# A change to a kernel

A Trainium2 kernel in raw Bass for eight cores. Each change is traced through the code before it is run; then its result is given, and at the end why.

## The inputs

From the reference program:

~~~python
kernel_name = 'mk_prb_d1_jaxref_1024_2ffdf8'
def setup_inputs(seed: int = 0):
    np.random.seed(seed)
    _w = jnp.asarray
    def _L0_attn_setup():
        import jax, jax.numpy as jnp
        import numpy as np
        D_MODEL = 1024
        D_STATE = 128
        D_CONV = 4
        EXPAND = 2
        HEADDIM = 64
        D_INNER = EXPAND * D_MODEL
        NHEADS = D_INNER // HEADDIM
        CONV_DIM = D_INNER + 2 * D_STATE
        D_IN_PROJ = 2 * D_INNER + 2 * D_STATE + NHEADS
        EPS = 1e-05
        B, L = (2, 4096)
        key = jax.random.key(seed)
        ks = jax.random.split(key, 8)
        return {'x': jax.random.normal(ks[0], (B, L, D_MODEL), dtype=jnp.float32), 'in_proj_w': jax.random.normal(ks[1], (D_MODEL, D_IN_PROJ), dtype=jnp.float32) * 0.02, 'conv_w': jax.random.normal(ks[2], (D_CONV, CONV_DIM), dtype=jnp.float32) * 0.2, 'conv_b': jnp.zeros((CONV_DIM,), dtype=jnp.float32), 'norm_w': jnp.ones((D_INNER,), dtype=jnp.float32), 'out_proj_w': jax.random.normal(ks[3], (D_INNER, D_MODEL), dtype=jnp.float32) * 0.02, 'dt_bias': jax.random.normal(ks[4], (NHEADS,), dtype=jnp.float32) * 0.1, 'A_log': jax.random.normal(ks[5], (NHEADS,), dtype=jnp.float32) * 0.1, 'D': jnp.ones((NHEADS,), dtype=jnp.float32)}
    _L0_attn_in = _L0_attn_setup()
    def _L0_ffn_setup():
        import jax, jax.numpy as jnp
        import numpy as np
        NUM_EXPERTS = 8
        TOP_K = 2
        N_EMBD = 1024
        B, T = (4, 2048)
        key = jax.random.key(seed)
        k_x, k_g, k_e = jax.random.split(key, 3)
        x = jax.random.normal(k_x, (B, T, N_EMBD), dtype=jnp.float32)
        scale = 1.0 / np.sqrt(N_EMBD)
        gate_w = jax.random.uniform(k_g, (NUM_EXPERTS, N_EMBD), dtype=jnp.float32, minval=-scale, maxval=scale)
        expert_w = jax.random.uniform(k_e, (NUM_EXPERTS, N_EMBD, N_EMBD), dtype=jnp.float32, minval=-scale, maxval=scale)
        return {'x': x, 'gate_w': gate_w, 'expert_w': expert_w}
    _L0_ffn_in = _L0_ffn_setup()
    _d = {
        "L0_attn_x": _L0_attn_in["x"],
        "L0_attn_in_proj_w": _L0_attn_in["in_proj_w"],
        "L0_attn_conv_w": _L0_attn_in["conv_w"],
        "L0_attn_conv_b": _L0_attn_in["conv_b"],
        "L0_attn_norm_w": _L0_attn_in["norm_w"],
        "L0_attn_out_proj_w": _L0_attn_in["out_proj_w"],
        "L0_attn_dt_bias": _L0_attn_in["dt_bias"],
        "L0_attn_A_log": _L0_attn_in["A_log"],
        "L0_attn_D": _L0_attn_in["D"],
        "L0_ffn_gate_w": _L0_ffn_in["gate_w"],
        "L0_ffn_expert_w": _L0_ffn_in["expert_w"],
    }
    _x0 = _d["L0_attn_x"]
    _d["L0_attn_x"] = jax.random.normal(jax.random.fold_in(jax.random.key(seed), 1), (8, 2048, 1024), dtype=_x0.dtype)
    del _x0
    return _d
~~~

## The kernel

This version passes the check below. Parts that the changes do not touch are left out, as marked.

~~~python
import numpy as np
import ml_dtypes
import concourse.bass as bass
import concourse.mybir as mybir
from concourse.bass_utils import run_bass_kernel_spmd
from contextlib import ExitStack
F32 = mybir.dt.float32
BF16 = mybir.dt.bfloat16
U32 = mybir.dt.uint32
I32 = mybir.dt.int32
BF = ml_dtypes.bfloat16
AF = mybir.ActivationFunctionType
ALU = mybir.AluOpType
AX = mybir.AxisListType
L = 2048
D = 1024
DI = 2048
NH = 32
HP = 64
NCH = 16
NK = 8
NE = 8
NSLOT = 39
# ... lines 24 to 29 stand in the diff
C_CB = 72
C_NW = 90
C_DTB = 106
C_ALOG = 138
# ... lines 34 to 45 left out
B_ID = 0
B_LTS = 128
B_ONE = 256
B_MLE = 384
B_IOT = 512
B_END = 640
def unit(n):
    if n < 16:
# ... lines 54 to 60 stand in the diff
        self.of = {}
    def add(self, key):
        self.of[key] = self.n
        self.n += 1
def transpose_uses():
    r = Ring()
    for c in range(8):
        r.add(("xn", c))
# ... lines 69 to 74 stand in the diff
        if n == 12:
# ... lines 76 to 83 stand in the diff
def build_nc():
    nc = bass.Bass("TRN2", target_bir_lowering=False,
                   dynamic_dma_scratch_size=2048)
    d = {}
    def di(name, shape, dt):
        d[name] = nc.dram_tensor(name, shape, dt, kind="ExternalInput").ap()
    di("x", [L, D], F32)
    di("wx", [18, 128, NK * 128], F32)
    di("wz", [4, 128, NK * 512], F32)
    di("wdg", [128, NK * 40], F32)
    di("wo", [16, 128, D], F32)
    di("we", [NE, 128, NK * D], F32)
    di("cf", [128, C_END], F32)
    di("cb", [128, B_END], BF16)
# ... lines 98 to 104 stand in the diff
        E = top.enter_context
        def sem(name):
            return E(nc.semaphore(name))
        cf_ld = sem("cf_ld")
        id_ld = sem("id_ld")
        cb_ld = sem("cb_ld")
        wdg_ld = sem("wdg_ld")
# ... lines 112 to 116 left out
        rstd = sem("rstd")
        nbias = sem("nbias")
        xn_act = sem("xn_act")
# ... lines 120 to 125 stand in the diff
        halo = sem("halo")
        xb_ev = sem("xb_ev")
# ... lines 128 to 135 stand in the diff
        a_neg = sem("a_neg")
        dt_abs = sem("dt_abs")
        dt_sp = sem("dt_sp")
# ... lines 139 to 165 left out
        sx_ld = [sem("sx_ld%d" % i) for i in range(3)]
# ... lines 167 to 189 left out
        def at(name, cols, dt, off):
            return nc.alloc_sbuf_tensor_at(name, [128, cols], dt, offset=off)
# ... lines 192 to 195 left out
        CB = at("CB", B_END, BF16, o)
        o += B_END * 2
        WDG = at("WDG", NK * 40, BF16, o)
        o += NK * 40 * 2
# ... lines 200 to 203 left out
        WST = at("WST", 512, BF16, o)
# ... lines 205 to 231 left out
        HALO = at("HALO", 19 * 4, BF16, o)
        o += 192
        BFM = at("BFM", L, BF16, o)
        o += L * 2
        CFM = at("CFM", L, BF16, o)
        o += L * 2
        BGO = o
        BTM = at("BTM", L, BF16, BGO)
        GT = at("GT", L, BF16, BGO + L * 2)
        SXF = [at("SXF%d" % i, D, BF16, BGO + i * 2048) for i in range(3)]
        ZST = [at("ZST%d" % i, 512, BF16, BGO + 6144 + i * 1024)
               for i in range(2)]
        o += L * 4
        XNO = o
        XN = at("XN", NK * L, BF16, XNO)
        WOUT = at("WOUT", 16 * D, BF16, XNO)
        o += NK * L * 2
        WEO = o
        WE = [at("WE%d" % k, NE * D, BF16, WEO + k * NE * D * 2)
              for k in range(NK)]
        o += NE * NK * D * 2
# ... lines 253 to 256 left out
        WT = [at("WT%d" % i, NK * 128, BF16, room(i, 4)) for i in range(8)]
# ... lines 258 to 297 left out
        HOTP = [at("HOTP%d" % i, D, BF16, room(3, 5 + i)) for i in range(2)]
        HOTV = [at("HOTV%d" % i, 8 * 200, BF16, room(1 + i, 5))
                for i in range(2)]
# ... lines 301 to 307 stand in the diff
        p += 16384
        XB = [at("XB%d" % i, 1028, BF16, p + i * 2080) for i in range(2)]
        XTT = [at("XTT%d" % i, D, BF16, p + i * 2080) for i in range(2)]
# ... lines 311 to 321 left out
        SXO = [WZO + 8192, WZO + 12288]
        w = WEO
        def rooms(name, n, cols, dt, first=()):
            nonlocal w
            size = cols * (4 if dt == F32 else 2)
            made = []
            for i in range(n):
                if i < len(first):
                    made.append(at("%s%d" % (name, i), cols, dt, first[i]))
                else:
                    made.append(at("%s%d" % (name, i), cols, dt, w))
                    w += size
            return made
        SX = rooms("SX", 3, DI, BF16, SXO)
        SZ = rooms("SZ", 3, DI, BF16)
        DTX = rooms("DTX", 2, DI, BF16, [WZO, XSTO])
        XD = rooms("XD", 2, DI, BF16, [WZO + 4096])
        XC = rooms("XC", NXC, D, F32)
        U = rooms("U", NXC, D, BF16)
# ... lines 341 to 348 stand in the diff
        PA = E(nc.psum_tensor([128, 2048], F32))
        PT = E(nc.psum_tensor([128, 1024], F32))
        PZ = E(nc.psum_tensor([128, 1024], F32))
        PTB = PT[:].bitcast(BF16)
        ident = CB[:, B_ID:B_ID + 128]
        def v3(ap, a):
            return ap.rearrange("p (a b) -> p a b", a=a)
# ... lines 356 to 359 left out
        def tpb(key, bf=False):
            b = tp.of[key] % 2
            if bf:
                return PTB[:, b * 1024:(b + 1) * 1024]
# ... lines 364 to 379 stand in the diff
        tp_order = list(tp.of)
        def tp_wait(e, key):
            n = tp.of[key]
            if n >= 2:
                event, count = read_out(tp_order[n - 2])
                e.wait_ge(event, count)
        def wt_of(ft):
            return ft % 8, ft // 8 + 1
        def z_bank(u):
            return u % 2 if u >= 6 else 0
        def silu_out(n):
            ft, half = unit(n)
            if ft == 0:
# ... lines 393 to 399 stand in the diff
                            ).then_inc(x_ld[c], 16)
# ... lines 401 to 418 stand in the diff
                if c < 8:
                    e.wait_ge(xn_act, c + 1)
                elif c % 2:
# ... lines 422 to 432 left out
            e.dma_start(out=CB[:, 128:], in_=d["cb"][:, 128:]
                        ).then_inc(cb_ld, 16)
            for c in range(8, NCH):
# ... lines 436 to 446 stand in the diff
            for u in range(z_after(NXU - 1), NZU):
                store_z(u)
            def out_weights(kt):
# ... lines 450 to 460 left out
            def chunk_x(c):
                b = c % 3
                if c == 2:
# ... lines 464 to 472 stand in the diff
                    e.wait_ge(e_mm, NSLOT)
                if c >= 3:
                    e.wait_ge(gate, c - 2)
# ... lines 476 to 487 left out
            def last_out():
                c = NCH - 1
                b = c % NXC
                for j in range(2):
                    sl = slice(j * 512, j * 512 + 512)
                    e.wait_ge(fin, NCH + j)
# ... lines 494 to 501 stand in the diff
                if s == 24:
                    chunk_x(0)
                    chunk_x(1)
# ... lines 505 to 524 left out
        def prog_gpsimd(e):
            def proj_weights(ft):
                b, nth = wt_of(ft)
                if nth == 2:
                    e.wait_ge(xh_mm, 8 + b + 1)
                if nth == 3:
                    e.wait_ge(xh_mm, 16 + 2 * b + 2)
                e.dma_start(out=WT[b][:], in_=d["wx"][ft]
                            ).then_inc(wt_ld[b], 16)
            def z_weights(blk):
                if blk >= 2:
                    e.wait_ge(z_mm, 16 * (blk - 1))
                e.dma_start(out=WZ[blk % 2][:], in_=d["wz"][blk]
                            ).then_inc(wz_ld[blk % 2], 16)
# ... lines 539 to 542 left out
            def expert(i):
                for k in range(NK):
                    expert_row(i, k)
            def rstd_of(c):
                e.wait_ge(ln_st, c + 1)
                e.tensor_scalar(RSTD[:, c:c + 1], MV[:, 2 * c + 1:2 * c + 2],
                                EPS, None, ALU.add).then_inc(rstd, 1)
# ... lines 550 to 556 left out
                                ).then_inc(nbias, 1)
            def slot_in(s):
                if s == 0:
# ... lines 560 to 566 stand in the diff
                    out=XST[s % 3][:], out_offset=None, in_=xnd,
# ... lines 568 to 589 stand in the diff
                shift_of(c + 1)
# ... lines 591 to 598 stand in the diff
                    proj_weights(n - 1)
                if n == 10:
                    z_weights(1)
                if n == 17:
                    z_weights(2)
                if n == 18 or n == 20:
                    proj_weights(7 + n // 2)
                if n == 25:
                    z_weights(3)
# ... lines 608 to 612 left out
                if n == 20:
                    e.wait_ge(xn_tr, NCH)
# ... lines 615 to 643 left out
            def add_second(c):
                b = c % NXC
                e.wait_ge(y1_ld[b], 16 * (c // NXC + 1))
                e.indirect_dma_start(
# ... lines 648 to 650 left out
                    compute_op=ALU.add).then_inc(y2_add[b], 16)
# ... lines 652 to 654 left out
            for c in range(NCH):
                e.wait_ge(ssq, c + 1)
                e.tensor_scalar(RMS[:, c:c + 1], SS[:, c:c + 1], EPS, None,
                                ALU.add).then_inc(ms_eps, 1)
# ... lines 659 to 665 left out
        def prog_tensor(e):
            def xn_transpose(c):
# ... lines 668 to 675 left out
                tp_wait(e, ("xn", c))
                dst = tpb(("xn", c), True)
                for k in range(NK):
                    li = e.transpose(dst[:, k * 128:(k + 1) * 128],
# ... lines 680 to 686 stand in the diff
                    e.wait_ge(dl_ev, 1)
                dst = PZ[:, 512 + (c % 8) * 40:552 + (c % 8) * 40]
                for k in range(NK):
                    li = e.matmul(dst, XN[:, k * L + c * 128:
                                          k * L + (c + 1) * 128],
# ... lines 692 to 711 stand in the diff
                            WT[b][:, k * 128:(k + 1) * 128],
# ... lines 713 to 719 stand in the diff
                if 1 <= u <= 6:
                    e.wait_ge(z_ev, u)
                if u == 7:
# ... lines 723 to 726 left out
                for k in range(NK):
                    li = e.matmul(
                        PZ[:, b * 512:(b + 1) * 512],
                        XN[:, k * L + c * 128:k * L + (c + 1) * 128],
# ... lines 731 to 736 stand in the diff
                e.matmul(tpb(("seg", 0)), CF[:, C_MSEG:C_MSEG + 128], DTA[:],
                         start=True, stop=True).then_inc(seg_mm, 1)
                tp_wait(e, ("seg", 1))
                dst = tpb(("seg", 1))
                e.matmul(dst[:, 0:480], CF[:, C_MAFT:C_MAFT + 128],
                         DTA[:, 0:480], start=True, stop=False)
                e.matmul(dst[:, 0:480], CF[:, C_MMID:C_MMID + 128],
                         DTA[:, 32:512], start=False, stop=True
                         ).then_inc(seg_mm, 1)
            def ranks():
                e.wait_ge(cb_ld, 16)
                e.wait_ge(sel, 1)
                tp_wait(e, ("rank", 0))
                dst = tpb(("rank", 0))
                e.matmul(dst[:, 0:128], CB[:, B_LTS:B_LTS + 128], MSUM[:],
                         start=True, stop=False)
                for c in range(NCH - 1):
                    m = NCH - 1 - c
                    e.matmul(v3(dst[:, (c + 1) * 8:128], m),
# ... lines 756 to 758 left out
                for c in range(NCH):
                    li = e.matmul(dst[:, 128:136], CB[:, B_ONE:B_ONE + 128],
                                  MSUM[:, c * 8:(c + 1) * 8],
                                  start=(c == 0), stop=(c == NCH - 1))
                li.then_inc(rank_mm, 1)
            def slot_ids(g):
                if g == 0:
                    tp_wait(e, ("ids", 0))
                dst = tpb(("ids", 0))[:, 0:200]
                e.wait_ge(hot, g + 1)
                for i in range(8):
                    li = e.matmul(dst, HOTP[g % 2][:, i * 128:(i + 1) * 128],
                                  HOTV[g % 2][:, i * 200:(i + 1) * 200],
                                  start=(g == 0 and i == 0),
                                  stop=(g == 3 and i == 7))
                li.then_inc(ids_mm, 1)
            for c in range(8):
# ... lines 776 to 788 stand in the diff
                    segments()
                if n == 12:
                    ranks()
                if 15 <= n < 19:
                    slot_ids(n - 15)
            def products(q4):
                tp_wait(e, ("g", q4))
                dst = tpb(("g", q4))
                for j in range(4):
                    c = 4 * q4 + j
                    li = e.matmul(dst[:, j * 128:(j + 1) * 128],
                                  BFM[:, c * 128:(c + 1) * 128],
# ... lines 801 to 806 stand in the diff
                dst = tpb(("slot", s), True)
                for k in range(NK):
                    li = e.transpose(dst[:, k * 128:(k + 1) * 128],
                                     XST[s % 3][:, k * 128:(k + 1) * 128],
                                     ident)
                li.then_inc(st_tr, 1)
            def slot_expert(s):
                if s == 0:
                    e.wait_ge(we_ld, 16 * NK * NE)
                if s < 2:
                    e.wait_ge(acc0, NXU - 1 + s)
# ... lines 818 to 824 left out
                held = e.get_value_cache()
                for k in range(NK):
                    for j in range(2):
                        li = e.matmul(
# ... lines 829 to 832 left out
                            start=(k == 0), stop=(k == NK - 1))
                        e.free_register(held.lookup(
                            (first + j * 512) * 2 + (WEO + k * 16384)).val)
                e.free_register(held.lookup(first * 2).val)
                e.free_register(held.lookup(first + 512).val)
                e.free_register(held.lookup((first + 512) * 2).val)
                e.free_register(reg)
                li.then_inc(e_mm, 1)
            def p_half(c, h):
# ... lines 842 to 848 stand in the diff
                    e.wait_ge(s_new, 2 * c + h)
                dst = PZ if c == 0 else PA
                for j in range(2):
                    if c > 0:
                        o_ = j * 512
                        e.matmul(dst[:, j * 512:(j + 1) * 512], ident,
                                 S[c % 2][h][:, o_:o_ + 512],
                                 start=True, stop=False)
                for j in range(2):
                    o_ = h * 1024 + j * 512
                    li = e.matmul(dst[:, j * 512:(j + 1) * 512],
                                  BTM[:, c * 128:(c + 1) * 128],
                                  DTX[c % 2][:, o_:o_ + 512],
                                  start=(c == 0), stop=True)
                li.then_inc(p_mm, 1)
            def y_half(c, h):
# ... lines 865 to 875 left out
                dst = PZ[:] if c == 0 else PA[:, 1024:2048]
                for j in range(2):
                    if c > 0:
                        o_ = j * 512
                        e.matmul(dst[:, j * 512:(j + 1) * 512],
# ... lines 881 to 883 left out
                for j in range(2):
                    o_ = h * 1024 + j * 512
                    li = e.matmul(dst[:, j * 512:(j + 1) * 512],
# ... lines 887 to 889 left out
                li.then_inc(y_mm, 1)
            def y_transpose(c):
# ... lines 892 to 896 left out
                for k in range(16):
                    li = e.transpose(PTB[:, k * 128:(k + 1) * 128],
                                     GG[c % 2][:, k * 128:(k + 1) * 128],
                                     ident)
                    if k % 8 == 7:
                        li.then_inc(yt_tr, 1)
            def out_proj(c):
# ... lines 904 to 908 left out
                if c < NCH - 1:
                    order = [(k, j) for k in range(16) for j in range(2)]
                else:
                    order = [(k, j) for j in range(2) for k in range(16)]
                for k, j in order:
                    if k % 8 == 0 and j == 0:
                        e.wait_ge(yt_ev, 2 * c + k // 8 + 1)
                    li = e.matmul(PZ[:, j * 512:(j + 1) * 512],
                                  GTT[c % 2][:, k * 128:(k + 1) * 128],
                                  WOUT[:, k * D + j * 512:
                                       k * D + (j + 1) * 512],
                                  start=(k == 0), stop=(k == 15))
                    if c == NCH - 1 and k == 15:
# ... lines 922 to 927 stand in the diff
            e.wait_ge(route, 1)
# ... lines 929 to 934 stand in the diff
                if s == NSLOT - 5:
                    p_half(0, 0)
                if s == NSLOT - 4:
# ... lines 938 to 958 left out
        def prog_scalar(e):
            def normalise(c):
# ... lines 961 to 963 left out
                e.activation(XNT[c][:], XR[c][:], AF.Identity,
                             scale=RSTD[:, c:c + 1], bias=NB[:, c:c + 1]
                             ).then_inc(xn_act, 1)
            def xn_out(c):
                e.wait_ge(xn_tr, c + 1)
                e.copy(v3(XN[:], NK)[:, :, c * 128:(c + 1) * 128],
                       v3(tpb(("xn", c), True), NK)
                       ).then_inc(xn_ev, 1)
            def x_out(n):
                ft, half = unit(n)
                b = n % 2
                ps = PA[:, b * 1024:(b + 1) * 1024]
                e.wait_ge(xh_mm, n + 1)
                if n >= 2:
                    e.wait_ge(conv, n - 1)
                if half == 0:
                    e.copy(HALO[:, (1 + ft) * 4:(2 + ft) * 4],
                           ps[:, 1020:1024]).then_inc(halo, 1)
                    e.copy(XB[b][:, 0:4], HALO[:, 0:4])
                else:
                    e.wait_ge(halo, ft + 1)
                    e.copy(XB[b][:, 0:4], HALO[:, (1 + ft) * 4:(2 + ft) * 4])
                e.copy(XB[b][:, 4:1028], ps).then_inc(xb_ev, 1)
                if n >= 2:
                    e.wait_ge(silu, n - 1)
                e.activation(ACC[b][:], ps, AF.Identity,
                             scale=CF[:, C_CW + ft * 4:C_CW + ft * 4 + 1],
                             bias=CF[:, C_CB + ft:C_CB + ft + 1]
                             ).then_inc(acc0, 1)
# ... lines 993 to 1002 stand in the diff
                    e.wait_ge(z_st[u % 4], 16 * (u // 4))
                e.activation(ZST[u % 4][:],
                             PZ[:, z_bank(u) * 512:(z_bank(u) + 1) * 512],
                             AF.Silu
                             ).then_inc(z_ev, 1)
            def dt_out(h):
                e.wait_ge(dl_mm, 8 * (h + 1))
                src = v3(PZ[:, 512:832], 8)
                e.copy(v3(DTR[:], NCH)[:, h * 8:(h + 1) * 8, :],
                       src[:, :, 0:32])
# ... lines 1013 to 1018 stand in the diff
                    normalise(c + 1)
# ... lines 1020 to 1035 stand in the diff
                    dt_out(1)
                if n < NXU:
                    for u in range(z_after(n - 1), z_after(n)):
                        z_out(u)
# ... lines 1040 to 1048 left out
                if n == 11:
                    e.wait_ge(seg_mm, 1)
                    e.activation(EC[:], tpb(("seg", 0)), AF.Exp)
                    e.activation(E2[:], tpb(("seg", 0)), AF.Exp, scale=-1.0
                                 ).then_inc(seg_exp, 1)
                    e.wait_ge(seg_mm, 2)
                    e.activation(WST[:, 0:480], tpb(("seg", 1))[:, 0:480],
                                 AF.Exp).then_inc(wst_ev, 1)
            def out_weight(kt):
                e.wait_ge(wo_ld[kt % 2], 16 * (kt // 2 + 1))
                e.activation(WOUT[:, kt * D:(kt + 1) * D], WOS[kt % 2][:],
                             AF.Identity, scale=CF[:, C_NW + kt:C_NW + kt + 1]
                             ).then_inc(wo_cast, 1)
            def slot_t_out(s):
                e.wait_ge(st_tr, s + 1)
                if s < 2:
                    e.wait_ge(conv, NXU - 1 + s)
                else:
                    e.wait_ge(e_mm, s - 1)
                e.copy(XTT[s % 2][:], tpb(("slot", s), True)
                       ).then_inc(st_ev, 1)
            def y_out(c, h):
                e.wait_ge(y_mm, 2 * c + h + 1)
                if c == 0 and h == 0:
                    e.wait_ge(z_st[2], 16 * 16)
                    e.wait_ge(z_st[3], 16 * 16)
                if c == 0 and h == 1:
                    e.wait_ge(e_mm, NSLOT)
                if c >= 1:
                    e.wait_ge(t1, 2 * (c - 1) + h + 1)
                e.copy(YB[h][:], PZ[:] if c == 0 else PA[:, 1024:2048]
                       ).then_inc(yb_ev, 1)
            def yt_out(c, h):
                e.wait_ge(yt_tr, 2 * c + h + 1)
                if c >= 2:
                    e.wait_ge(o_mm, c - 1)
                e.copy(GTT[c % 2][:, h * 1024:(h + 1) * 1024],
# ... lines 1086 to 1113 stand in the diff
            def stats(c):
                e.wait_ge(x_ld[c], 16)
                e.drain()
                e.bn_stats(BST[:, 0:6], XR[c][:, 0:512])
                e.bn_stats(BST[:, 6:12], XR[c][:, 512:1024])
                e.drain()
                e.bn_aggr(MV[:, 2 * c:2 * c + 2], BST[:]).then_inc(ln_st, 1)
            def x_conv(n):
                ft, half = unit(n)
# ... lines 1123 to 1125 left out
                for t in range(1, 4):
                    if t > 1:
                        e.drain()
                    li = e.scalar_tensor_tensor(
                        ACC[b][:], XB[b][:, 4 - t:1028 - t],
# ... lines 1131 to 1136 stand in the diff
                                inner(MXP[:], NCH, 8), ALU.is_equal)
                e.drain()
                e.tensor_tensor(v3(PRI[:], NCH), v3(EQ[:], NCH),
# ... lines 1140 to 1147 left out
            def dt_first():
# ... lines 1149 to 1151 left out
                e.tensor_tensor(v3(DTR[:], NCH), v3(DTR[:], NCH),
                                mid(CF[:, C_DTB:C_DTB + NH], NCH, NH), ALU.add)
# ... lines 1154 to 1156 left out
            def top_two():
# ... lines 1158 to 1161 left out
                e.scalar_tensor_tensor(LG2[:], M1[:], -3e38, LOG[:],
                                       ALU.mult, ALU.add)
# ... lines 1164 to 1170 left out
                e.tensor_tensor(MSUM[:], M1[:], M2[:], ALU.add
                                ).then_inc(sel, 1)
            def dt_second():
                e.wait_ge(dt_sp, 2)
                e.scalar_tensor_tensor(DTF[:], DTR[:], 0.0, DTE[:],
                                       ALU.max, ALU.add)
# ... lines 1177 to 1181 left out
                e.tensor_scalar(TOP1[:], DLT[:], 1.0, None, ALU.add)
# ... lines 1183 to 1198 left out
            def positions():
                e.wait_ge(rank_mm, 1)
                ps = tpb(("rank", 0))
# ... lines 1202 to 1214 left out
                e.tensor_tensor(SINC[:], SBAS[:], SLT[:], ALU.add)
                e.tensor_scalar(SBAS[:], SBAS[:], 128.0, None, ALU.mult)
                e.drain()
                e.tensor_tensor(v3(POS[:], NCH), v3(ps[:, 0:128], NCH),
                                mid(SBAS[:], NCH, 8), ALU.add
# ... lines 1220 to 1238 left out
            def one_hot(g):
# ... lines 1240 to 1247 left out
                e.scalar_tensor_tensor(OFFS[:, i8], SLOT[:, i8], -128.0,
                                       POSF[:, i8], ALU.mult, ALU.add)
# ... lines 1250 to 1265 left out
                for i, part in enumerate((WHI, WMID, WLO)):
                    li = e.tensor_tensor(
                        hv[:, :, 80 + i * 40:120 + i * 40], v3(HIT[:], 8),
                        inner(part[:, i8], 8, 40), ALU.mult)
                li.then_inc(hot, 1)
            def ids_out():
                e.wait_ge(ids_mm, 4)
                ps = tpb(("ids", 0))
# ... lines 1274 to 1276 left out
                e.scalar_tensor_tensor(IDF[:], ps[:, 40:80], 128.0, IDF[:],
                                       ALU.mult, ALU.add)
                e.tensor_tensor(WSL[:], WSL[:], ps[:, 120:160], ALU.add)
                e.drain()
# ... lines 1281 to 1297 stand in the diff
                if n == 8:
                    dt_second()
                if n == 11:
# ... lines 1301 to 1307 left out
                    one_hot(n - 13)
                if n == 18:
                    ids_out()
# ... lines 1311 to 1318 stand in the diff
                                v3(tpb(("g", q4)), 4),
                                mid(CB[:, B_MLE:B_MLE + 128], 4, 128),
                                ALU.mult).then_inc(g_ev, 1)
# ... lines 1322 to 1329 left out
            def decay_x(c):
                b = c % 3
                e.wait_ge(sx_ld[b], 16 * (c // 3 + 1))
# ... lines 1333 to 1338 left out
                e.tensor_tensor(v3(DTX[c % 2][:], HP), v3(SX[b][:], HP),
                                mid(DTER[:, c * NH:(c + 1) * NH], HP, NH),
                                ALU.mult).then_inc(dtx, 1)
            def skip_x(c):
                if c == 1:
                    e.wait_ge(e_mm, NSLOT)
                e.tensor_tensor(v3(XD[c % 2][:], HP), v3(SX[c % 3][:], HP),
                                mid(DVB[:], HP, NH), ALU.mult
                                ).then_inc(xd, 1)
            def state_new(c, h):
                e.wait_ge(p_mm, 2 * c + h + 1)
                src = PZ[:] if c == 0 else PA[:, 0:1024]
                e.tensor_tensor(v3(S[(c + 1) % 2][h][:], 32), v3(src, 32),
                                mid(WST[:, c * NH:(c + 1) * NH], 32, NH),
                                ALU.mult).then_inc(s_new, 1)
            def decay_y(c, h):
# ... lines 1355 to 1358 left out
                e.tensor_tensor(v3(T1[:, sl], 32), v3(YB[h][:], 32),
                                mid(EC[:, c * NH:(c + 1) * NH], 32, NH),
                                ALU.mult).then_inc(t1, 1)
            def gating(c):
                b = c % 3
                e.drain()
                e.tensor_tensor(T2[:], T1[:], XD[c % 2][:], ALU.add)
# ... lines 1366 to 1370 left out
                e.tensor_tensor(GG[c % 2][:], T2[:], SZ[b][:], ALU.mult
                                ).then_inc(gate, 1)
            def residual(c):
# ... lines 1374 to 1377 left out
                e.scalar_tensor_tensor(XC[b][:], PZ[:], RMS[:, c:c + 1],
                                       XC[b][:], ALU.mult, ALU.add
                                       ).then_inc(o_ev, 1)
            def expert_sum(c):
# ... lines 1382 to 1385 left out
                e.tensor_tensor(XC[b][:], U[b][:], XC[b][:], ALU.add
                                ).then_inc(u_sum if c == NCH - 1 else fin, 1)
            def last_residual():
# ... lines 1389 to 1392 left out
                for j in range(2):
                    sl = slice(j * 512, j * 512 + 512)
                    e.wait_ge(o_mm, NCH + j)
                    e.scalar_tensor_tensor(XC[b][:, sl], PZ[:, sl],
                                           RMS[:, c:c + 1], XC[b][:, sl],
                                           ALU.mult, ALU.add
                                           ).then_inc(fin, 1)
            for s in range(NSLOT):
                if s + 1 in G_AFTER:
                    products_out(G_AFTER.index(s + 1))
# ... lines 1403 to 1443 left out
def _perm():
    f = np.arange(DI)
    return (f % NH) * HP + f // NH
def _consts(conv_w, conv_b, norm_w, dt_bias, a_log, dvec):
    pm = _perm()
    ch = np.concatenate([DI + np.arange(256), pm])
# ... lines 1450 to 1478 left out
def make_inputs(L0_attn_x, L0_attn_in_proj_w, L0_attn_conv_w, L0_attn_conv_b,
# ... lines 1480 to 1486 left out
    def tiles(w, n, f):
        return np.ascontiguousarray(
            w.reshape(NK, 128, n, f).transpose(2, 1, 0, 3)
            .reshape(n, 128, NK * f))
    wxbc = np.concatenate([wi[:, 2 * DI:2 * DI + 256], wi[:, DI:2 * DI][:, pm]],
                          axis=1)
    wdg = np.concatenate([wi[:, 2 * DI + 256:], f32(L0_ffn_gate_w).T], axis=1)
# ... lines 1494 to 1497 left out
    shared = dict(
        wx=tiles(wxbc, 18, 128), wz=tiles(wi[:, :DI][:, pm], 4, 512),
        wdg=np.ascontiguousarray(wdg.reshape(NK, 128, 40).transpose(1, 0, 2)
                                 .reshape(128, NK * 40)),
        wo=np.ascontiguousarray(f32(L0_attn_out_proj_w)[pm]
                                .reshape(16, 128, D)),
        we=np.ascontiguousarray(we.reshape(NE, NK, 128, D).transpose(0, 2, 1, 3)
                                .reshape(NE, 128, NK * D)),
# ... lines 1506 to 1513 left out
~~~

## The check

Each version is built for the chip and then run in the instruction-level simulator with its race detector on. The run must end, and the outputs must be finite and agree with the reference within bounds. A version can fail by a data race, a semaphore race, a deadlock, NaN or inf, wrong values, a read of memory that it has not written, or a refusal by the build. The simulator fills memory that was never written with NaN and refuses most reads of bytes that still belong to an earlier tile.

## Change 1, to the kernel above

~~~diff
--- before.py
+++ after.py
@@ -24,6 +24,7 @@
 EPS = 1e-5
 NXC = 6
 G_AFTER = [4, 7, 10, 13]
+BT_AFTER = [16, 19]
 NXU = 36
 NZU = 64
 C_CW = 0
@@ -54,7 +55,7 @@
         return n % 8, n // 8
     return 8 + (n - 16) // 2, (n - 16) % 2
 def z_after(n):
-    return 6 + 2 * (n - 7) if n >= 8 else max(n - 1, 0)
+    return 4 + 2 * (n - 7) if n >= 8 else max(n - 3, 0)
 class Ring:
     def __init__(self):
         self.n = 0
@@ -69,6 +70,8 @@
     for n in range(NXU):
         if n < 8:
             r.add(("xn", 8 + n))
+        if unit(max(n - 2, 0))[0] >= 2:
+            r.add(("xt", n - 2))
         if n == 11:
             r.add(("seg", 0))
             r.add(("seg", 1))
@@ -76,8 +79,12 @@
             r.add(("rank", 0))
         if n == 15:
             r.add(("ids", 0))
+    r.add(("xt", NXU - 2))
+    r.add(("xt", NXU - 1))
     for s in range(NSLOT):
         r.add(("slot", s))
+        if s in BT_AFTER:
+            r.add(("bt", BT_AFTER.index(s)))
         if s in G_AFTER:
             r.add(("g", G_AFTER.index(s)))
     return r
@@ -98,7 +105,7 @@
     out = nc.dram_tensor("out", [L, D], F32, kind="ExternalOutput").ap()
     xnd = nc.dram_tensor("xnd", [L, D], BF16, kind="Internal").ap()
     ysd = nc.dram_tensor("ysd", [NSLOT * 128, D], BF16, kind="Internal").ap()
-    sxd = nc.dram_tensor("sxd", [DI, L], BF16, kind="Internal").ap()
+    sxd = nc.dram_tensor("sxd", [2, 16, 128, D], BF16, kind="Internal").ap()
     szd = nc.dram_tensor("szd", [NCH, 128, DI], BF16, kind="Internal").ap()
     tp = transpose_uses()
     with ExitStack() as top:
@@ -120,6 +127,7 @@
         xn_pool = sem("xn_pool")
         xn_tr = sem("xn_tr")
         xn_ev = sem("xn_ev")
+        xn_evd = sem("xn_evd")
         dl_mm = sem("dl_mm")
         dl_ev = sem("dl_ev")
         xh_mm = sem("xh_mm")
@@ -128,8 +136,11 @@
         acc0 = sem("acc0")
         conv = sem("conv")
         silu = sem("silu")
-        sx_st = [sem("sx_st%d" % i) for i in range(4)]
-        btm_ld = sem("btm_ld")
+        xt_tr = sem("xt_tr")
+        xt_ev = sem("xt_ev")
+        sx_st = [sem("sx_st%d" % i) for i in range(2)]
+        bt_tr = sem("bt_tr")
+        bt_ev = sem("bt_ev")
         z_mm = sem("z_mm")
         z_ev = sem("z_ev")
         z_st = [sem("z_st%d" % i) for i in range(4)]
@@ -301,7 +312,7 @@
         p = o
         XSTO = p
         XST = [at("XST%d" % i, D, BF16, p + i * 2048) for i in range(3)]
-        SXF.append(at("SXF3", D, BF16, p + 4096))
+        SXE = [SXF[2], at("SXF3", D, BF16, p + 4096)]
         p += 3 * 2048
         WZO = p
         WZ = [at("WZ%d" % i, NK * 512, BF16, p + i * 8192) for i in range(2)]
@@ -341,8 +352,8 @@
         S0 = rooms("S0_", 2, D, BF16)
         S = [S0, S1]
         YB = [YB0, rooms("YB1_", 1, D, BF16)[0]]
-        T1, T2, SQJ = [rooms(n, 1, DI, BF16)[0]
-                       for n in ("T1", "T2", "SQJ")]
+        T1, T2 = [rooms(n, 1, DI, BF16)[0] for n in ("T1", "T2")]
+        SQJ = rooms("SQJ", 2, DI, BF16)
         GG = rooms("GG", 2, DI, BF16)
         GTT = rooms("GTT", 2, DI, BF16)
         assert w <= WEO + 8 * 16384
@@ -364,16 +375,24 @@
             return PT[:, b * 512:(b + 1) * 512]
         STORED = [n for n in range(NXU) if unit(n)[0] >= 2]
         sx_no = {n: i for i, n in enumerate(STORED)}
+        def xn_out_of(c):
+            if c >= 8 and c % 2 == 0:
+                return xn_evd, (c - 6) // 2
+            return xn_ev, (c + 1 if c < 8 else 8 + (c - 7) // 2)
         def read_out(key):
             kind, i = key
             if kind == "xn":
-                return xn_ev, i + 1
+                return xn_out_of(i)
             if kind == "seg":
                 return (seg_exp, wst_ev)[i], 1
             if kind == "rank":
                 return rank_ev, 1
             if kind == "ids":
                 return ids_ev, 2
+            if kind == "xt":
+                return xt_ev, sx_no[i] + 1
+            if kind == "bt":
+                return bt_ev, i + 1
             if kind == "g":
                 return g_ev, i + 1
             return st_ev, i + 1
@@ -393,7 +412,7 @@
                 return BFM[:, half * D:(half + 1) * D]
             if ft == 1:
                 return CFM[:, half * D:(half + 1) * D]
-            return SXF[sx_no[n] % 4][:]
+            return SXF[sx_no[n] % 2][:]
         def prog_sync(e):
             def tokens(c):
                 e.dma_start(out=XR[c][:], in_=d["x"][c * 128:(c + 1) * 128, :]
@@ -401,18 +420,17 @@
             def store_x(n):
                 m = sx_no[n]
                 ft, half = unit(n)
-                e.wait_ge(silu, n + 1)
-                e.dma_start(out=sxd[(ft - 2) * 128:(ft - 1) * 128,
-                                    half * D:(half + 1) * D],
-                            in_=SXF[m % 4][:]).then_inc(sx_st[m % 4], 16)
+                e.wait_ge(xt_ev, m + 1)
+                e.dma_start(out=sxd[half, ft - 2], in_=SXE[m % 2][:]
+                            ).then_inc(sx_st[m % 2], 16)
             def store_z(u):
                 blk, c = u // 16, u % 16
                 e.wait_ge(z_ev, u + 1)
                 e.dma_start(out=szd[c, :, blk * 512:(blk + 1) * 512],
                             in_=ZST[u % 4][:]).then_inc(z_st[u % 4], 16)
             def all_stored():
-                for i in range(4):
-                    e.wait_ge(sx_st[i], 16 * 8)
+                for i in range(2):
+                    e.wait_ge(sx_st[i], 16 * 16)
                 for i in range(4):
                     e.wait_ge(z_st[i], 16 * 16)
             def store_tokens(c):
@@ -436,11 +454,11 @@
                 tokens(c)
             for c in range(10):
                 store_tokens(c)
-            for n in range(NXU + 1):
+            for n in range(NXU + 2):
                 if n < 6:
                     store_tokens(10 + n)
-                if n >= 1 and n - 1 in sx_no:
-                    store_x(n - 1)
+                if n - 2 in sx_no:
+                    store_x(n - 2)
                 if n < NXU:
                     for u in range(z_after(n - 1), z_after(n)):
                         store_z(u)
@@ -464,9 +482,11 @@
                     e.wait_ge(e_mm, NSLOT)
                 if c >= 3:
                     e.wait_ge(xd, c - 2)
-                e.dma_start_transpose(
-                    out=v3(SX[b][:], 1), in_=sxd[:, c * 128:(c + 1) * 128]
-                ).then_inc(sx_ld[b], 16)
+                t = c % 8
+                e.dma_start(
+                    out=v3(SX[b][:], 16),
+                    in_=sxd[c // 8, :, :, t * 128:(t + 1) * 128].rearrange(
+                        "f p c -> p f c")).then_inc(sx_ld[b], 16)
             def chunk_z(c):
                 b = c % 3
                 if c == 0:
@@ -494,8 +514,6 @@
                     e.dma_start(out=out[c * 128:(c + 1) * 128, sl],
                                 in_=XC[b][:, sl]).then_inc(out_st[b], 16)
             all_stored()
-            e.dma_start_transpose(out=v3(BTM[:], NCH), in_=BFM[:]
-                                  ).then_inc(btm_ld, 16)
             for s in range(NSLOT):
                 if s < 16:
                     out_weights(s)
@@ -560,7 +578,7 @@
                     e.wait_ge(ids_ev, 2)
                     e.wait_ge(xnd_st, 16 * NCH)
                 if s == 2:
-                    e.wait_ge(sx_st[3], 16 * 8)
+                    e.wait_ge(sx_st[1], 16 * 16)
                 if s >= 3:
                     e.wait_ge(st_tr, s - 2)
                 e.indirect_dma_start(
@@ -568,22 +586,18 @@
                     in_offset=bass.IndirectOffsetOnAxis(
                         ap=IDX[:, s:s + 1], axis=0)
                 ).then_inc(xs_ld[s % 3], 16)
-            e.dma_start(out=WDG[:], in_=d["wdg"]).then_inc(wdg_ld, 16)
-            proj_weights(0)
-            proj_weights(1)
             e.memset(HALO[:], 0.0).then_inc(zero, 1)
             e.memset(MHALF[:], -0.5).then_inc(mhalf, 1)
             e.wait_ge(mhalf, 1)
             for c in range(8):
                 rstd_of(c)
                 shift_of(c)
-                if c == 4 or c == 5:
-                    proj_weights(c - 2)
-                if c == 6:
-                    z_weights(0)
-                if c == 7:
-                    proj_weights(4)
-            proj_weights(5)
+                if c == 0:
+                    e.dma_start(out=WDG[:], in_=d["wdg"]).then_inc(wdg_ld, 16)
+                if c == 1 or c == 3:
+                    proj_weights(c // 2)
+                if c == 5 or c == 7:
+                    proj_weights((c - 1) // 2)
             for c in range(8, NCH, 2):
                 rstd_of(c)
                 rstd_of(c + 1)
@@ -591,8 +605,12 @@
                 e.tensor_scalar(XNT[c][:], XR[c][:], MV[:, 2 * c:2 * c + 1],
                                 RSTD[:, c:c + 1], ALU.subtract, ALU.mult
                                 ).then_inc(xn_pool, 1)
-                if c < 12:
-                    proj_weights(6 + (c - 8) // 2)
+                if c == 8:
+                    proj_weights(4)
+                    z_weights(0)
+                    proj_weights(5)
+                if c == 10 or c == 12:
+                    proj_weights(c // 2 + 1)
             for n in range(4, NXU + 1):
                 e.wait_ge(xh_mm, n)
                 if 9 <= n <= 16:
@@ -680,7 +698,8 @@
                                      XNT[c][:, k * 128:(k + 1) * 128], ident)
                 li.then_inc(xn_tr, 1)
             def dt_gate(c):
-                e.wait_ge(xn_ev, c + 1)
+                event, count = xn_out_of(c)
+                e.wait_ge(event, count)
                 if c == 0:
                     e.wait_ge(wdg_ld, 16)
                 if c == 8:
@@ -692,20 +711,19 @@
                                   WDG[:, k * 40:(k + 1) * 40],
                                   start=(k == 0), stop=(k == NK - 1))
                 li.then_inc(dl_mm, 1)
-            def x_proj(n):
+            def x_proj(n, parts):
                 ft, half = unit(n)
                 b, nth = wt_of(ft)
                 e.wait_ge(wt_ld[b], 16 * nth)
                 if n >= 2:
                     e.wait_ge(acc0, n - 1)
-                if n == 0:
-                    order = [(k, j) for j in range(2) for k in range(NK)]
+                if half == 0:
+                    e.wait_ge(xn_ev, 4 * (parts[-1] + 1))
                 else:
-                    order = [(k, j) for k in range(NK) for j in range(2)]
-                    e.wait_ge(xn_ev, 8 * (half + 1))
-                for k, j in order:
-                        if n == 0 and k == 0:
-                            e.wait_ge(xn_ev, 4 * (j + 1))
+                    e.wait_ge(xn_ev, 12)
+                    e.wait_ge(xn_evd, 4)
+                for k in range(NK):
+                    for j in parts:
                         li = e.matmul(
                             PA[:, (n % 2) * 1024 + j * 512:
                                (n % 2) * 1024 + (j + 1) * 512],
@@ -713,7 +731,8 @@
                             XN[:, k * L + half * D + j * 512:
                                k * L + half * D + (j + 1) * 512],
                             start=(k == 0), stop=(k == NK - 1))
-                li.then_inc(xh_mm, 1)
+                if parts[-1] == 1:
+                    li.then_inc(xh_mm, 1)
             def z_proj(u):
                 blk, c = u // 16, u % 16
                 e.wait_ge(wz_ld[blk % 2], 16 * (blk // 2 + 1))
@@ -731,6 +750,16 @@
                         WZ[blk % 2][:, k * 512:(k + 1) * 512],
                         start=(k == 0), stop=(k == NK - 1))
                 li.then_inc(z_mm, 1)
+            def x_transpose(n):
+                m = sx_no[n]
+                e.wait_ge(silu, n + 1)
+                tp_wait(e, ("xt", n))
+                dst = tpb(("xt", n), True)
+                for t in range(8):
+                    li = e.transpose(dst[:, t * 128:(t + 1) * 128],
+                                     SXF[m % 2][:, t * 128:(t + 1) * 128],
+                                     ident)
+                li.then_inc(xt_tr, 1)
             def segments():
                 e.wait_ge(dt_a, 1)
                 tp_wait(e, ("seg", 0))
@@ -776,13 +805,17 @@
                 xn_transpose(c)
                 if c >= 1:
                     dt_gate(c - 1)
+                if c == 4 or c == 5:
+                    x_proj(c - 4, [0])
             for n in range(NXU):
-                x_proj(n)
+                x_proj(n, [1] if n < 2 else [0, 1])
                 if n < 8:
                     xn_transpose(8 + n)
                     dt_gate(7 + n)
                 if n == 7:
                     dt_gate(15)
+                if n - 2 in sx_no:
+                    x_transpose(n - 2)
                 for u in range(z_after(n - 1), z_after(n)):
                     z_proj(u)
                 if n == 11:
@@ -801,6 +834,14 @@
                                   CFM[:, c * 128:(c + 1) * 128],
                                   start=True, stop=True)
                 li.then_inc(g_mm, 1)
+            def b_transpose(i):
+                tp_wait(e, ("bt", i))
+                dst = tpb(("bt", i), True)
+                for t in range(8):
+                    c = i * 8 + t
+                    li = e.transpose(dst[:, t * 128:(t + 1) * 128],
+                                     BFM[:, c * 128:(c + 1) * 128], ident)
+                li.then_inc(bt_tr, 1)
             def slot_transpose(s):
                 e.wait_ge(xs_ld[s % 3], 16 * (s // 3 + 1))
                 tp_wait(e, ("slot", s))
@@ -842,7 +883,7 @@
                 e.wait_ge(dtx, c + 1)
                 if c == 0 and h == 0:
                     e.wait_ge(z_ev, NZU)
-                    e.wait_ge(btm_ld, 16)
+                    e.wait_ge(bt_ev, 2)
                 if c == 1 and h == 0:
                     e.wait_ge(e_ev, NSLOT)
                 if 2 * c + h > 0:
@@ -922,6 +963,8 @@
                         li.then_inc(o_mm, 1)
                 if c < NCH - 1:
                     li.then_inc(o_mm, 1)
+            x_transpose(NXU - 2)
+            x_transpose(NXU - 1)
             slot_transpose(0)
             for u in range(z_after(NXU - 1), NZU):
                 z_proj(u)
@@ -929,6 +972,8 @@
             for s in range(NSLOT):
                 if s + 1 < NSLOT:
                     slot_transpose(s + 1)
+                    if s + 1 in BT_AFTER:
+                        b_transpose(BT_AFTER.index(s + 1))
                     if s + 1 in G_AFTER:
                         products(G_AFTER.index(s + 1))
                 slot_expert(s)
@@ -993,10 +1038,21 @@
             def x_silu(n):
                 e.wait_ge(conv, n + 1)
                 m = sx_no.get(n, 0)
-                if m >= 4:
-                    e.wait_ge(sx_st[m % 4], 16 * (m // 4))
+                if m >= 2:
+                    e.wait_ge(xt_tr, m - 1)
                 e.activation(silu_out(n), ACC[n % 2][:], AF.Silu
                              ).then_inc(silu, 1)
+            def xt_out(n):
+                m = sx_no[n]
+                e.wait_ge(xt_tr, m + 1)
+                if m >= 2:
+                    e.wait_ge(sx_st[m % 2], 16 * (m // 2))
+                e.copy(SXE[m % 2][:], tpb(("xt", n), True)
+                       ).then_inc(xt_ev, 1)
+            def bt_out(i):
+                e.wait_ge(bt_tr, i + 1)
+                e.copy(BTM[:, i * 1024:(i + 1) * 1024], tpb(("bt", i), True)
+                       ).then_inc(bt_ev, 1)
             def z_out(u):
                 e.wait_ge(z_mm, u + 1)
                 if u >= 4:
@@ -1013,6 +1069,7 @@
                 e.copy(v3(LOG[:], NCH)[:, h * 8:(h + 1) * 8, :],
                        src[:, :, 32:40]).then_inc(dl_ev, 1)
             e.wait_ge(zero, 1)
+            e.activation(WST[:, 0:1], HALO[:, 0:1], AF.Identity)
             normalise(0)
             for c in range(8):
                 if c < 7:
@@ -1020,16 +1077,18 @@
                 xn_out(c)
             e.wait_ge(cf_ld, 16)
             for n in range(NXU + 1):
+                if n < NXU:
+                    x_out(n)
+                if n < 8 and n % 2:
+                    xn_out(8 + n)
                 if n < 8 and n % 2 == 0:
                     normalise(9 + n)
-                if n < NXU:
-                    x_out(n)
-                if n < 8:
-                    xn_out(8 + n)
                 if n == 0:
                     dt_out(0)
                 if n >= 1:
                     x_silu(n - 1)
+                if n - 2 in sx_no and n < NXU:
+                    xt_out(n - 2)
                 if n == 7:
                     e.activation(ANEG[:], CF[:, C_ALOG:C_ALOG + NH], AF.Exp
                                  ).then_inc(a_neg, 1)
@@ -1086,28 +1145,37 @@
                        PTB[:, h * 1024:(h + 1) * 1024]).then_inc(yt_ev, 1)
             def square(c):
                 e.wait_ge(gate, c + 1)
-                e.activation(SQJ[:], GG[c % 2][:], AF.Square,
+                e.activation(SQJ[c % 2][:], GG[c % 2][:], AF.Square,
                              scale=float(DI ** -0.5),
                              accum_out=SS[:, c:c + 1]).then_inc(ssq, 1)
+            xt_out(NXU - 2)
+            xt_out(NXU - 1)
             slot_t_out(0)
             for u in range(z_after(NXU - 1), NZU):
                 z_out(u)
             for s in range(NSLOT):
                 if s + 1 < NSLOT:
                     slot_t_out(s + 1)
+                if s + 1 in BT_AFTER:
+                    bt_out(BT_AFTER.index(s + 1))
                 if s == NSLOT - 3:
                     y_out(0, 0)
                 if 2 <= s < 18:
                     out_weight(s - 2)
-            for c in range(NCH + 1):
-                if 1 <= c < NCH:
+            y_out(0, 1)
+            y_out(1, 0)
+            y_out(1, 1)
+            yt_out(0, 0)
+            yt_out(0, 1)
+            square(0)
+            square(1)
+            for c in range(2, NCH + 1):
+                if c < NCH:
                     y_out(c, 0)
-                if c >= 1:
-                    yt_out(c - 1, 0)
+                yt_out(c - 1, 0)
                 if c < NCH:
                     y_out(c, 1)
-                if c >= 1:
-                    yt_out(c - 1, 1)
+                yt_out(c - 1, 1)
                 if c < NCH:
                     square(c)
         def prog_vector(e):
@@ -1131,6 +1199,11 @@
                         CF[:, C_CW + ft * 4 + t:C_CW + ft * 4 + t + 1],
                         ACC[b][:], ALU.mult, ALU.add)
                 li.then_inc(conv, 1)
+            def xn_out(c):
+                e.wait_ge(xn_tr, c + 1)
+                e.tensor_copy(v3(XN[:], NK)[:, :, c * 128:(c + 1) * 128],
+                              v3(tpb(("xn", c), True), NK)
+                              ).then_inc(xn_evd, 1)
             def first_of(m, mask):
                 e.drain()
                 e.tensor_tensor(v3(EQ[:], NCH), v3(m, NCH),
@@ -1281,17 +1354,17 @@
                 e.tensor_copy(IDX[:], IDF[:]).then_inc(ids_ev, 1)
                 e.tensor_tensor(WSL[:], WSL[:], ps[:, 160:200], ALU.add
                                 ).then_inc(ids_ev, 1)
-            for c in range(13):
+            for c in range(12):
                 stats(c)
             e.wait_ge(cf_ld, 16)
             e.tensor_copy(DVB[:], CF[:, C_DV:C_DV + NH])
             for n in range(NXU):
+                if n < 8 and n % 2 == 0:
+                    xn_out(8 + n)
                 x_conv(n)
-                if n == 0:
-                    stats(13)
-                    stats(14)
-                if n == 1:
-                    stats(15)
+                if n < 2:
+                    stats(12 + 2 * n)
+                    stats(13 + 2 * n)
                 if n == 7:
                     dt_first()
                     top_two()
@@ -1311,8 +1384,8 @@
             def products_out(q4):
                 e.wait_ge(g_mm, q4 + 1)
                 if q4 == 0:
-                    for i in range(4):
-                        e.wait_ge(sx_st[i], 16 * 8)
+                    for i in range(2):
+                        e.wait_ge(sx_st[i], 16 * 16)
                     for i in range(4):
                         e.wait_ge(z_st[i], 16 * 16)
                 e.tensor_tensor(v3(GT[:, q4 * 512:(q4 + 1) * 512], 4),
~~~

### Trace

1. Hunks in order.
- `BT_AFTER = [16, 19]`; `z_after` lowered by two.
- `transpose_uses`: new keys `("xt", n-2)`, two trailing xt keys, and two bt keys, all in the two-bank PT ring.
- `sxd` becomes `[2, 16, 128, D]`. Semaphores: `xn_evd`, `xt_tr`, `xt_ev`, `bt_tr`, `bt_ev` are added, `sx_st` goes from four to two, `btm_ld` is removed.
- `SXE` is SXF2 and SXF3; `SQJ` has two buffers; `xn_out_of` is added and `read_out` gains cases; `silu_out` uses two SXF buffers.
- Sync: `store_x` reads SXE, `all_stored` changes, `chunk_x` becomes a strided load, and the BTM DMA transpose goes.
- GpSimd: weight loads are reordered, and the slot 2 wait changes.
- Tensor: `x_proj(n, parts)`, `x_transpose`, `b_transpose`, and the `bt_ev` wait.
- Scalar: `xt_out`, `bt_out`, an early activation on WST, alternate `xn_out`, and a re-rolled tail.
- Vector: `xn_out` for even chunks, stats reordered, `sx_st` waits.

2. SQJ space. Bytes from WEO: SX 4096 (two of three placed elsewhere), SZ 12288, DTX 0, XD 4096, XC 24576, U 12288, S0 4096, YB1 2048, T1 and T2 8192, SQJ 8192, GG 8192, GTT 8192. The total is 96256 against 131072, so the assert holds.

3. Split evacuation counts. `xn_out_of(9)` gives `xn_ev` 9 and c=15 gives 12; c=8 gives `xn_evd` 1 and c=14 gives 4. Scalar runs `xn_out(8 + n)` at odd n below 8, four times, so `xn_ev` ends at 8+4=12. Vector runs it at even n, so `xn_evd` ends at 4. `x_proj` for half 1 waits for 12 and 4. The counts agree.

4. Early `x_proj`. At c=4 `x_proj(0, [0])` waits `xn_ev` 4, from chunks 0 to 3, and writes PA columns 0:512. At c=5 `x_proj(1, [0])` writes 1024:1536. The [1] parts come at n=0 and n=1 and wait `xn_ev` 8. Each part has its own bank and its own `start`, and `if parts[-1] == 1` posts `xh_mm` once per n. The weights for ft 0 and 1 are issued at GpSimd c=1 and c=3, with no WT wait for nth 1. This closes.

5. First 16 trips across engines. Vector's `xn_out(8)` waits `xn_tr` 9, posted after `x_proj(0, [1])`, which needs nothing from vector beyond statistics 0 to 7. `stats(12)` and `stats(13)` follow `x_conv(0)`; chunk 12 is transposed only at n=4. No cycle here.

6. SXF and SXE reuse. `x_silu` waits `xt_tr` m-1 before rewriting SXF[m % 2], which means transpose m-2 is done. `xt_out` waits `sx_st[m % 2]` at 16*(m // 2) before rewriting SXE. Tensor's `x_transpose(n-2)` at trip n needs `silu` n-1, posted by scalar in trip n-1. Both reuses are ordered.

7. Ring indices, worked by hand from `transpose_uses`:
- xn 0 to 11 take indices 0 to 11 (n=0 to 3 add no xt, since `unit` gives ft 0 or 1).
- n=4: xn12 is 12, xt2 is 13. n=5: 14, 15. n=6: 16, 17. n=7: xn15 is 18, xt5 is 19.
- n=8: xt6 is 20. n=9: xt7 is 21. n=10 and 11 have no xt (8 and 9 are ft 0 and 1); seg is 22 and 23.
- n=12: xt10 is 24, rank is 25. n=13: xt11 is 26. n=14: xt12 is 27.
- n=15: xt13 is 28, ids is 29. n=16: xt14 is 30. n=17: xt15 is 31.

The tensor loop issues in that order too: `x_transpose(n - 2)` precedes `segments`, `ranks` and `slot_ids`. So each bank is claimed in ring order.

8. Is each waited reader able to run by then? xt10 (24) waits on seg 0: `seg_exp` comes from scalar's n=11 trip, after tensor's n=11. Good. xt12 (27) waits on rank: `rank_ev` comes from vector after `rank_mm`, posted whole at tensor n=12. The call to `positions` is among left-out lines, but `one_hot(n - 13)` needs its result.

9. xt15 (31) is different. `tp_wait` takes `tp_order[29]`, which is `("ids", 0)`, and `read_out` returns `ids_ev, 2`. The ids tile is not a single-trip tile: `if 15 <= n < 19: slot_ids(n - 15)` accumulates over n=15, 16, 17 and 18, with `start` at g=0, i=0 and `stop` at g=3, i=7. Each call posts `ids_mm` once.

Can `ids_ev` reach 2 before tensor's n=17 `x_transpose(15)`? Both increments stand at the end of vector's `ids_out`, which begins `e.wait_ge(ids_mm, 4)`. Before that point tensor has run only `slot_ids(0)` and `slot_ids(1)`, so `ids_mm` is at most 2.

10. Following the wait. Tensor at n=17 runs `x_proj(17, [0, 1])`, then `x_transpose(15)`: `e.wait_ge(silu, 16)` passes, then it waits `ids_ev` >= 2. `slot_ids(2)` sits later in the same trip and `slot_ids(3)` in trip 18, both on the same instruction stream behind this wait. `ids_mm` stays at 2, vector stops in `ids_out` or earlier at `x_conv(18)`, and `ids_ev` stays at 0. The cycle does not depend on timing. The Trainium skill, on debugging hangs, names an unsatisfiable set of semaphore waits as a usual cause; its note that TensorE's queue can pull LDWEIGHTS ahead does not help, because MATMULs stay in program order.

Before the change no ring key came between ids and the slots, whose transposes start after trip 35, so this wait was met.

11. Does anything fail before trip 17? PT tiles: xt is 1024 bf16 columns, one 2 KiB bank, and its previous reader is always waited on. The early `e.activation(WST[:, 0:1], HALO[:, 0:1], ...)` follows `e.wait_ge(zero, 1)`, so HALO is written. For z, `z_after` is 4 at n=7 and 6 at n=8, so u=7 moves to n=9 and block 0's last, u=15, runs at n=13; `z_weights(2)` at GpSimd trip 17 needs `z_mm` 16, already met. No earlier race appears.

12. Later places. `b_transpose` and `bt_out` order match the ring (slot, then bt or g). `sx_st` totals of 16*16 match 32 stored tiles over two buffers. `sxd[half, ft-2]` and the `chunk_x` index `c // 8` with t = c % 8 agree. These are not reached.

13. Weighing. The one fault found is certain on every schedule: tensor waits at trip 17 for a reader that needs tensor's own trips 17 and 18. The forecast is a hang.

Verdict before the run: it deadlocks (chance of passing: 3 in 100).

### Result

The version deadlocked.

~~~text
DeadlockException: Deadlock detected!
simulate(): machine quiescent with 5 timeline(s) still parked — deadlock:
  Core 0: PE waits for DVE, DVE waits for ACT, ACT waits for PE.
  Core 0: PE is stuck at I-1268 (EventSemaphore, just before kernel.py:759): ids_ev (Sem178) is 0 and must be >= 2. DVE I-6499 (TensorCopy, kernel.py:1354) would add 1, but comes 14 instructions after I-6485, where DVE is stuck; 1 more instruction would add to it.
  Core 0: DVE is stuck at I-6485 (EventSemaphore, just before kernel.py:1197): xb_ev (Sem143) is 18 and must be >= 19. ACT I-7533 (TensorCopy, kernel.py:1031) would add 1, but comes 13 instructions after I-7520, where ACT is stuck; 17 more instructions would add to it.
  Core 0: ACT is stuck at I-7520 (EventSemaphore, just before kernel.py:1050): xt_tr (Sem147) is 11 and must be >= 12. PE I-1276 (Matmult, kernel.py:759) would add 1, but comes 8 instructions after I-1268, where PE is stuck; 20 more instructions would add to it.
  Core 0: PL is stuck at I-8446 (EventSemaphore, just before kernel.py:558): xh_mm (Sem141) is 18 and must be >= 19. PE I-1324 (Matmult, kernel.py:727) would add 1, but comes 56 instructions after I-1268, where PE is stuck; 17 more instructions would add to it.
  Core 0: SP is stuck at I-8899 (EventSemaphore, just before kernel.py:424): xt_ev (Sem148) is 11 and must be >= 12. ACT I-7522 (TensorCopy, kernel.py:1050) would add 1, but comes 2 instructions after I-7520, where ACT is stuck; 20 more instructions would add to it.
~~~

## Trying a fix

Steps 9 and 10: PE's I-1268 is xt15's wait, `ids_ev` 0 of 2; ACT's `xt_tr` 11 of 12 and DVE's `xb_ev` 18 of 19 follow. The `ids` bank must stay out of the ring until `ids_out`; placeholder `ids` keys send xt15 and xt16 to the other bank.

~~~diff
--- before.py
+++ after.py
@@ -78,6 +78,6 @@
         if n == 12:
             r.add(("rank", 0))
-        if n == 15:
-            r.add(("ids", 0))
+        if 15 <= n < 18:
+            r.add(("ids", n - 15))
     r.add(("xt", NXU - 2))
     r.add(("xt", NXU - 1))
~~~

The ids keys take indices 29, 31 and 33; xt14, xt15 and xt16 take 30, 32 and 34 and follow one another through `xt_ev`. xt17, at 35, waits for `ids_ev` 2, which needs only trips up to 18. Two added keys leave every later bank's parity unchanged. The risk is a fault hidden behind trip 17, mainly in the re-rolled scalar tail, whose partner lines are left out; it seems the smaller likelihood. Chance of passing: 80 in 100.

The patched version passed the check.

The run ends and passes, so the forecast is borne out: `xt17` at 35 gets its `ids_ev`, and nothing hidden behind trip 17 fails the check, the re-rolled scalar tail included (the patched version was not run on a chip). The patch cures the fault. It gives up bank alternation around the open tile: `xt15` and `xt16` share bank 0 with `xt14`, each waiting for the one before to be copied out.

## Why change 1 failed

The rule is the code's: a tile's bank may be reclaimed only after the tile has been read out, which for ids comes after its last matmul. The kernel before the change has the same `slot_ids`, but no key stood between ids and the slots. A chip would likely hang too (not run): the Trainium skill's page on debugging hangs lists unsatisfiable semaphore waits as a cause.

The trace in hindsight. The verdict was right, by the real cause. Step 9 decided it. Step 10 named `x_conv(18)` as a possible stop for vector, and the message confirms it.

Step 12 is false in "These are not reached": `sxd[half, ft-2]` stands in `store_x`, and SP had issued 11 such stores when it stopped. `b_transpose`, `all_stored` and `chunk_x` were indeed not reached in that run; the patched version reaches them and passes.

Step 8 leaned on the left-out call of `positions`. The first result settles the doubts of steps 5, 8 and 11 up to trip 17, and the patched version's pass settles the later places for the check.

To carry over. When new users are put into a rotating buffer ring, check each tile that is filled over several loop trips: the next user of its buffer (here two positions later) must not wait for its reader before the last fill on the same engine's queue.
